# Attention first pass: interleaving the next group's transpose with the q/k projection, and two sets of router columns in PSUM

A Trainium2 kernel in raw Bass, reviewed for correctness before it was run.

## The reference

~~~python
import numpy as np
import jax
import jax.numpy as jnp
def _softmax(x, axis=-1):
    return jax.nn.softmax(x, axis=axis)
def _gelu(x):
    return jax.nn.gelu(x, approximate=True)
def _silu(x):
    return jax.nn.silu(x)
def _sigmoid(x):
    return jax.nn.sigmoid(x)
def _layernorm(x, axis=-1, eps=1e-05):
    m = jnp.mean(x, axis=axis, keepdims=True)
    v = jnp.var(x, axis=axis, keepdims=True)
    return (x - m) / jnp.sqrt(v + eps)
def _scatter_add(tgt, idx, src, axis=0):
    return tgt.at[idx].add(src)
def _segment_sum(src, seg, n):
    return jax.ops.segment_sum(src, seg, n)
kernel_name = 'mk_macaron_d1_jaxref_r4_9f8d67'
def setup_inputs(seed: int=0):
    np.random.seed(seed)
    _w = jnp.asarray
    def _L0_attn_setup():
        import math
        import jax, jax.numpy as jnp
        import numpy as np
        N_HEAD = 16
        def _rope_cos_sin(l, head_dim):
            scale = jnp.arange(0, head_dim, 2, dtype=jnp.float32)[:head_dim // 2]
            freqs = 1.0 / 10000.0 ** scale
            angles = jnp.arange(l, dtype=jnp.float32)[:, None] * freqs[None, :]
            return (jnp.cos(angles), jnp.sin(angles))
        def _rope_apply(x, cos, sin):
            b, l, h, hd = x.shape
            xp = x.astype(jnp.float32).reshape(b, l, h, hd // 2, 2)
            xr, xi = (xp[..., 0], xp[..., 1])
            c = cos[None, :, None, :]
            s = sin[None, :, None, :]
            out_r = xr * c - xi * s
            out_i = xr * s + xi * c
            out = jnp.stack([out_r, out_i], axis=-1).reshape(b, l, h, hd)
            return out.astype(x.dtype)
        key = jax.random.key(seed)
        ks = jax.random.split(key, 9)
        b, l, d = (2, 512, 256)
        sc = 1.0 / math.sqrt(d)
        inp = {'x': jax.random.normal(ks[0], (b, l, d), dtype=jnp.float32), 'Wq': jax.random.normal(ks[1], (d, d), dtype=jnp.float32) * sc, 'bq': jnp.zeros((d,), dtype=jnp.float32), 'Wk': jax.random.normal(ks[2], (d, d), dtype=jnp.float32) * sc, 'bk': jnp.zeros((d,), dtype=jnp.float32), 'Wv': jax.random.normal(ks[3], (d, d), dtype=jnp.float32) * sc, 'bv': jnp.zeros((d,), dtype=jnp.float32), 'Wo': jax.random.normal(ks[4], (d, d), dtype=jnp.float32) * sc, 'bo': jnp.zeros((d,), dtype=jnp.float32)}
        return inp
    _L0_attn_in = _L0_attn_setup()
    def _L0_ffn_setup():
        import jax, jax.numpy as jnp
        import numpy as np
        B, S, H, E, I, K = (2, 512, 256, 8, 256, 2)
        ALPHA, LIMIT = (1.702, 7.0)
        key = jax.random.key(seed)
        ks = jax.random.split(key, 5)
        sc = 0.02
        return {'hidden_states': jax.random.normal(ks[0], (B, S, H), jnp.float32), 'router_weight': jax.random.normal(ks[1], (H, E), jnp.float32) * sc, 'gate_up_proj': jax.random.normal(ks[2], (E, H, 2 * I), jnp.float32) * sc, 'gate_up_proj_bias': jnp.zeros((E, 2 * I), jnp.float32), 'down_proj': jax.random.normal(ks[3], (E, I, H), jnp.float32) * sc, 'down_proj_bias': jnp.zeros((E, H), jnp.float32)}
    _L0_ffn_in = _L0_ffn_setup()
    _d = {'L0_attn_x': _L0_attn_in['x'], 'L0_attn_Wq': _L0_attn_in['Wq'], 'L0_attn_bq': _L0_attn_in['bq'], 'L0_attn_Wk': _L0_attn_in['Wk'], 'L0_attn_bk': _L0_attn_in['bk'], 'L0_attn_Wv': _L0_attn_in['Wv'], 'L0_attn_bv': _L0_attn_in['bv'], 'L0_attn_Wo': _L0_attn_in['Wo'], 'L0_attn_bo': _L0_attn_in['bo'], 'L0_ffn_router_weight': _L0_ffn_in['router_weight'], 'L0_ffn_gate_up_proj': _L0_ffn_in['gate_up_proj'], 'L0_ffn_gate_up_proj_bias': _L0_ffn_in['gate_up_proj_bias'], 'L0_ffn_down_proj': _L0_ffn_in['down_proj'], 'L0_ffn_down_proj_bias': _L0_ffn_in['down_proj_bias']}
    _x0 = _d['L0_attn_x']
    _d['L0_attn_x'] = jax.random.normal(jax.random.fold_in(jax.random.key(seed), 1), (1, 4096, 256), dtype=_x0.dtype)
    del _x0
    return _d
def reference(L0_attn_x, L0_attn_Wq, L0_attn_bq, L0_attn_Wk, L0_attn_bk, L0_attn_Wv, L0_attn_bv, L0_attn_Wo, L0_attn_bo, L0_ffn_router_weight, L0_ffn_gate_up_proj, L0_ffn_gate_up_proj_bias, L0_ffn_down_proj, L0_ffn_down_proj_bias):
    def _L0_attn_ref(x, Wq, bq, Wk, bk, Wv, bv, Wo, bo):
        import math
        import jax, jax.numpy as jnp
        import numpy as np
        N_HEAD = 16
        def _rope_cos_sin(l, head_dim):
            scale = jnp.arange(0, head_dim, 2, dtype=jnp.float32)[:head_dim // 2]
            freqs = 1.0 / 10000.0 ** scale
            angles = jnp.arange(l, dtype=jnp.float32)[:, None] * freqs[None, :]
            return (jnp.cos(angles), jnp.sin(angles))
        def _rope_apply(x, cos, sin):
            b, l, h, hd = x.shape
            xp = x.astype(jnp.float32).reshape(b, l, h, hd // 2, 2)
            xr, xi = (xp[..., 0], xp[..., 1])
            c = cos[None, :, None, :]
            s = sin[None, :, None, :]
            out_r = xr * c - xi * s
            out_i = xr * s + xi * c
            out = jnp.stack([out_r, out_i], axis=-1).reshape(b, l, h, hd)
            return out.astype(x.dtype)
        b, l, d = x.shape
        h = N_HEAD
        hd = d // h
        q = (x @ Wq + bq).reshape(b, l, h, hd)
        k = (x @ Wk + bk).reshape(b, l, h, hd)
        v = (x @ Wv + bv).reshape(b, l, h, hd)
        cos, sin = _rope_cos_sin(l, hd)
        q = _rope_apply(q, cos, sin)
        k = _rope_apply(k, cos, sin)
        score = jnp.einsum('blhd,bmhd->bhlm', q, k) / math.sqrt(hd)
        ctx = jnp.einsum('bhlm,bmhd->blhd', score, v).reshape(b, l, d)
        return ctx @ Wo + bo
    def _L0_ffn_ref(hidden_states, router_weight, gate_up_proj, gate_up_proj_bias, down_proj, down_proj_bias):
        import jax, jax.numpy as jnp
        import numpy as np
        B, S, H, E, I, K = (2, 512, 256, 8, 256, 2)
        ALPHA, LIMIT = (1.702, 7.0)
        Bt, St, Ht = hidden_states.shape
        x = hidden_states.reshape(-1, Ht)
        T = x.shape[0]
        logits = x @ router_weight
        top_vals, top_idx = jax.lax.top_k(logits, K)
        scores = jax.nn.softmax(top_vals, axis=-1)
        w = jnp.zeros((T, E), x.dtype).at[jnp.arange(T)[:, None], top_idx].set(scores)
        gu = jnp.einsum('th,ehf->tef', x, gate_up_proj) + gate_up_proj_bias
        gate = gu[..., ::2]
        up = gu[..., 1::2]
        gate = jnp.minimum(gate, LIMIT)
        up = jnp.clip(up, -LIMIT, LIMIT)
        glu = gate * jax.nn.sigmoid(gate * ALPHA)
        act = (up + 1.0) * glu
        down = jnp.einsum('tei,eih->teh', act, down_proj) + down_proj_bias
        out = jnp.einsum('te,teh->th', w, down)
        return out.reshape(Bt, St, Ht)
    x = L0_attn_x
    x = x + 0.5 * _L0_ffn_ref(_layernorm(x, axis=-1), L0_ffn_router_weight, L0_ffn_gate_up_proj, L0_ffn_gate_up_proj_bias, L0_ffn_down_proj, L0_ffn_down_proj_bias)
    x = x + _L0_attn_ref(_layernorm(x, axis=-1), L0_attn_Wq, L0_attn_bq, L0_attn_Wk, L0_attn_bk, L0_attn_Wv, L0_attn_bv, L0_attn_Wo, L0_attn_bo)
    x = x + 0.5 * _L0_ffn_ref(_layernorm(x, axis=-1), L0_ffn_router_weight, L0_ffn_gate_up_proj, L0_ffn_gate_up_proj_bias, L0_ffn_down_proj, L0_ffn_down_proj_bias)
    return x
_drawn_inputs = setup_inputs
def setup_inputs(seed=0):
    import zlib
    import numpy as np
    out = dict(_drawn_inputs(seed))
    spreads = {'L0_attn_bq': (0.0, 0.1),
     'L0_attn_bk': (0.0, 0.1),
     'L0_attn_bv': (0.0, 0.1),
     'L0_attn_bo': (0.0, 0.8),
     'L0_ffn_gate_up_proj_bias': (0.0, 0.685),
     'L0_ffn_down_proj_bias': (0.0, 0.1)}
    factors = {}
    for name, (base, spread) in spreads.items():
        noise = np.random.default_rng([zlib.crc32(name.encode()), seed]).standard_normal(out[name].shape)
        drawn = base * np.exp(spread * noise) if base else spread * noise
        out[name] = jnp.asarray(drawn.astype(out[name].dtype))
    for name, factor in factors.items():
        out[name] = (out[name] * factor).astype(out[name].dtype)
    return out
~~~

## The kernel before

This version passed the check below.

Parts that the change does not touch are left out, as marked.

~~~python
from contextlib import ExitStack
import concourse.bass as bass
from concourse import mybir
ALU = mybir.AluOpType
ACT = mybir.ActivationFunctionType
AX = mybir.AxisListType
F32 = mybir.dt.float32
F32R = mybir.dt.float32r
BF16 = mybir.dt.bfloat16
I32 = mybir.dt.int32
U32 = mybir.dt.uint32
P = 128
T, H = 4096, 256
NT = T // P
NG = NT // 2
KC = H // P
E, I = 8, 256
F = 2 * I
TOPK = 2
HEADS, HD = 16, 16
ROT = 5
NQ = TOPK * NT
NS = T * TOPK // P + E
NP = NS // 2
FULL = T * TOPK // P + E - 1
RING = 4
QC = 8
QK = QC // 2
NQC = NQ // QC
PAD = 16
LIMIT, ALPHA = 7.0, 1.702
EPS = 1e-5
GLU_LIMIT = 6.9999536
MASKED = -3.0e38
SKIP = 16384.0
WEIGHTS_AT = {2: 0, 5: 1, 8: 2, 11: 3, 14: 4}
LOADS_AT = {5: 2, 8: 3, 11: 4, 14: 5}
C_ID, C_UP, C_BLK = 0, P, 2 * P
C_COS = 3 * P
C_SIN = C_COS + NT
C_P = C_SIN + NT * ROT
C_EPS = C_P + 2
C_E = C_EPS + 1
NCONST = C_E + E
NB = H + E
Q32, Q64 = 32, 64
WORK = 8192
def halves(s):
    return min(2, FULL - 2 * s) if isinstance(s, int) else 2
def wait(eng, sem, n):
    if not (isinstance(n, int) and n <= 0):
        eng.wait_ge(sem, n)
# ... lines 53 to 98 left out
def build(nc, x, Wq, bq, Wk, bk, Wv, bv, Wo, bo, Wr, Wup, bup, Wdn, bdn, consts, out):
    ctx = ExitStack()
    def sb(name, shape, dt):
        return ctx.enter_context(nc.sbuf_tensor(name, shape, dt))
    def sem(name):
        return ctx.enter_context(nc.semaphore(name))
    def scratch(name, shape, dt=F32):
        return nc.dram_tensor(name, shape, dt).ap()
    with ctx:
# ... lines 108 to 146 left out
        ps = ctx.enter_context(nc.psum_tensor("ps", [P, 8, 512], F32))
        ident = cst[:, C_ID:C_ID + P]
        def area(at, *shape, dt=F32):
            n = 1
            for d in shape:
                n *= d
            words = n // 2 if dt is BF16 else n
            assert at + words <= WORK
            v = work[:, at:at + words]
            if dt is not F32:
                v = v.bitcast(dt)
            names = "abcd"[:len(shape)]
# ... lines 159 to 219 left out
        class Layer(Norm):
            def __init__(self, n):
# ... lines 222 to 237 left out
                self.y_ps, self.y_sb = s("y_ps"), s("y_sb")
                self.y_loaded = [s(f"y_loaded_{j}") for j in range(4 if n else 2)]
                self.y_used = s("y_used")
        L = [Layer(0), Layer(1)]
        A = Norm(2)
# ... lines 243 to 248 left out
        q_T, q_hi, q_lo, o_ps, x_done = sem("q_T"), sem("q_hi"), sem("q_lo"), sem("o_ps"), sem("x_done")
        pre_ps, pre_done = sem("pre_ps"), sem("pre_done")
        out_stored = sem("out_stored")
        block = ctx.enter_context(nc.Block())
# ... lines 253 to 256 left out
        def spread(l, g, b):
            return sd_all[:, bass.ds(g * 2, 2)] if l is A else small[:, 8 + 2 * b:10 + 2 * b]
        def inverse_of(l, g, b, u=None):
            if l is L[1]:
                return inv_all[:, bass.ds(g * 2, 2)] if u is None else inv_all[:, bass.ds(g * 2 + u, 1)]
            return small[:, 12 + 2 * b:14 + 2 * b] if u is None else small[:, 12 + 2 * b + u:13 + 2 * b + u]
        def pair(v, g):
            return v[:, bass.ds(g * 2, 2)]
# ... lines 265 to 438 left out
        def _(act):
# ... lines 440 to 484 left out
            for g in range(NG):
                if g + 1 < NG:
                    k = (g + 1) % 4
                    wait(act, L[0].xn_stored[k], 16 * ((g + 1) // 4))
                    normalise(L[0], xn_f[k], g + 1, k % 2)
                norm_step(L[0], g, g % 2, first=g == 0)
# ... lines 491 to 524 left out
                        nc.scalar.activation(expert[:, :], ps[0:1, 5, 0:NS], ACT.Copy).then_inc(l.names, 1)
                    if n == 0 and ch == 2:
                        bias_row(7, 1)
                    if n == 0 and ch in (3, 4):
                        high_up(7, 1, ch - 3)
                    if n == 0 and ch == 5:
                        high_down(7, 1)
            def experts(l):
                def x_hi(s, b):
                    act.wait_ge(l.x_T, s + 1)
                    n = halves(s)
                    nc.scalar.activation(xT[0][:, b, 0:n],
                                         ps[:, b, :].rearrange("p (u c t) -> p u c t", u=2, c=KC)[:, 0:n], ACT.Copy).then_inc(l.x_hi, 1)
                def a_hi(s, b):
                    act.wait_ge(l.a_T, s + 1)
                    wait(act, l.y_ps, s - 1)
                    n = halves(s)
                    nc.scalar.activation(aTb[b][0][:, 0:n],
                                         ps[:, 6, :].rearrange("p (u c t) -> p u c t", u=2, c=KC)[:, 0:n], ACT.Copy).then_inc(l.a_hi, 1)
                def half_glu(s, b, u):
                    if u == 0:
                        wait(act, l.act, s - 1)
                    act.wait_ge(l.gu, s * 2 + u + 1)
                    nc.scalar.activation(glu[:, b, u, :],
                                         ps[:, 2 + 2 * b + u, :].rearrange("p (f c) -> p f c", c=2)[:, :, 0],
                                         ACT.Gelu_apprx_sigmoid).then_inc(l.glu, 1)
                def y_out(s, k, rounds):
                    act.wait_ge(l.y_ps, s + 1)
                    wait(act, l.scattered[k], 32 * rounds)
                    act.wait_ge(l.x_lo, s + 1)
                    for u in range(halves(s)):
                        ins = nc.scalar.activation(ysb[:, k, u, :], ps[:, 7, u * H:(u + 1) * H], ACT.Copy,
                                                   scale=slot_gate[:, k, u:u + 1])
                    ins.then_inc(l.y_sb, 1)
                def step(s, d, it):
                    b = (1 + d) % 2
                    if not (isinstance(s, int) and s + 1 >= NP):
                        x_hi(s + 1, 1 - b)
                    half_glu(s, b, 0)
                    if halves(s) == 2:
                        half_glu(s, b, 1)
                    a_hi(s - 1, 1 - b)
                    if not (isinstance(s, int) and s < 2):
                        y_out(s - 2, (d + 3) % RING, it - (d == 0))
                x_hi(0, 0)
                half_glu(0, 0, 0)
                x_hi(1, 1)
                half_glu(0, 0, 1)
                def body(it):
                    for d in range(RING):
                        step(it * RING + 1 + d, d, it)
                body(0)
                body(1)
                with act.Fori(2, (NP - 1) // RING) as it:
                    body(it)
                for s in range((NP - 1) // RING * RING + 1, NP):
                    step(s, (s - 1) % RING, (s - 1) // RING)
                y_out(NP - 2, (NP - 2) % RING, (NP - 2) // RING)
                a_hi(NP - 1, 1)
                y_out(NP - 1, (NP - 1) % RING, (NP - 1) // RING)
            gates(0)
            experts(L[0])
            act.wait_ge(qk_folded, 1)
            nc.scalar.activation(qk_w[0][:, :, :], qk_raw, ACT.Copy).then_inc(qk_hi, 1)
            def xT_high(g, b):
                act.wait_ge(A.x_T, g + 1)
                nc.scalar.activation(xT[0][:, b], ps[:, b, :].rearrange("p (u c t) -> p u c t", u=2, c=KC),
                                     ACT.Copy).then_inc(A.x_hi, 1)
            def qk_out(g, b, k):
                wait(act, q_stored[b], 16 * k)
                wait(act, k_lo, g - 1)
                for u in range(2):
                    act.wait_ge(qk_ps, g * 2 + u + 1)
                    ins = nc.scalar.activation(qk[:, b, u, :], ps[:, 2 + 2 * b + u, :], ACT.Copy)
                ins.then_inc(qk_sb, 1)
            def xn_high(g, j):
                wait(act, g_used, g - 1)
                nc.scalar.activation(xn1[0][:, j % 2, :, 0:H], xn_a[:, j], ACT.Copy).then_inc(xn_hi, 1)
            def scale_cos(g, b):
                act.wait_ge(qk_sb, g + 1)
                for u in range(2):
                    w = qk[:, b, u, :].rearrange("p (h j c) -> p h j c", j=HD // 2, c=2)
                    ins = nc.scalar.activation(w[:, :, 0, :], w[:, :, 0, :], ACT.Copy,
                                               scale=cst[:, bass.ds(g * 2 + (C_COS + u), 1)])
                ins.then_inc(rot_cos, 1)
            def store_q(g, b):
                act.dma_start(pair(q_dram, g), qk[:, b, :, 0:H]).then_inc(q_stored[b], 16)
            def k_high(g, b):
                act.wait_ge(rot_done, g + 1)
                wait(act, g_used, g)
                nc.scalar.activation(aT[0].rearrange("p u c k -> p u (c k)"), qk[:, b, :, H:2 * H],
                                     ACT.Copy).then_inc(k_hi, 1)
            def first_pass(g, j, it):
                b, static = j % 2, isinstance(g, int)
                if not (static and g >= NG):
                    wait(act, xn_lo, g - 3)
                    normalise(A, xn_a[:, j], g, b, first=1)
                if not (static and g < 2):
                    xn_high(g - 2, (j + 2) % 4)
                    scale_cos(g - 2, b)
                if not (static and not 1 <= g <= NG):
                    qk_out(g - 1, 1 - b, it * 2 + (j - 1) // 2)
                if not (static and g >= NG):
                    xT_high(g, b)
                if not (static and g >= NG - 1):
                    sqrt_var(A, 1 - b, g + 1)
                if not (static and g < 2):
                    k_high(g - 2, b)
                    store_q(g - 2, b)
            sqrt_var(A, 0, 0)
            stages(act, first_pass)
            first_pass(NG, NG % 4, NG // 4)
            act.wait_ge(mid_pe, 1)
            nc.scalar.activation(woT, ps[:, 0, :].rearrange("p (c v) -> p c v", c=KC), ACT.Copy).then_inc(mid_act, 1)
            first_pass(NG + 1, (NG + 1) % 4, (NG + 1) // 4)
            def q_high(g, b):
                act.wait_ge(q_T, g + 1)
                nc.scalar.activation(xT[0][:, b], ps[:, 2 + b, :].rearrange("p (u c t) -> p u c t", u=2, c=KC),
                                     ACT.Copy).then_inc(q_hi, 1)
            q_high(0, 0)
            q_high(1, 1)
            act.wait_ge(mid_pe, 4)
            nc.scalar.activation(qk_w[0][:, :, 0:NB], ps[:, 4:6, 0:NB], ACT.Copy).then_inc(mid_act, 1)
            q_high(2, 0)
            sqrt_var(L[1], 0, 0)
            def second_pass(g, j, it):
                b = j % 2
                static = isinstance(g, int)
                wait(act, L[1].xn_stored[j], 16 * it)
                normalise(L[1], xn_r[j], g, b)
                if not (static and g + 3 >= NG):
                    q_high(g + 3, 1 - b)
                act.wait_ge(L[1].xn, g + 1)
                act.dma_start(pair(xn_v[1], g)[:, :, 0:H - 1], xn_r[j][:, :, 1:H]).then_inc(L[1].xn_stored[j], 16)
                if not (static and g == NG - 1):
                    sqrt_var(L[1], 1 - b, g + 1)
            stages(act, second_pass)
            gates(1)
            experts(L[1])
        @block.tensor
        def _(pe):
            def transpose4(bank, src, n=2):
                for u in range(n):
                    for c in range(KC):
                        k = (u * KC + c) * P
                        ins = nc.tensor.transpose(ps[:, bank, k:k + P], src[:, u, c * P:(c + 1) * P], ident)
                return ins
            def bias(out, e, n):
                nc.tensor.matmul(out, select[:, bass.ds(e, 1), :].rearrange("p a m -> p (a m)"), biases[:, 0:n],
                                 start=True, stop=False)
            def product(out, st_hi, st_lo, mv_hi, mv_lo, stop, start=False):
                nc.tensor.matmul(out, st_hi, mv_hi, start=start, stop=False)
                nc.tensor.matmul(out, st_hi, mv_lo, start=False, stop=False)
                return nc.tensor.matmul(out, st_lo, mv_hi, start=False, stop=stop)
            pe.wait_ge(consts_loaded, 16)
            pe.wait_ge(consts_made, 1)
            pe.wait_ge(router_loaded, 32)
            def xn_transpose(l, g, j):
                pe.wait_ge(l.xn, g + 1)
                transpose4(j % 2, xn_f[j]).then_inc(l.xn_T, 1)
            def logits(l, g, b):
                pe.wait_ge(l.xn_Tsb, g + 1)
                for u in range(2):
                    for c in range(KC):
                        ins = nc.tensor.matmul(ps[:, 6 + b, u * E:(u + 1) * E], xTf[:, b, u, c, :],
                                               wr[:, c, :], start=(c == 0), stop=(c == KC - 1))
                ins.then_inc(l.logits, 1)
            def layer_norm_loop(l):
                xn_transpose(l, 0, 0)
                def step(g, j, it):
                    if not (isinstance(g, int) and g == NG - 1):
                        xn_transpose(l, g + 1, (j + 1) % 4)
# ... lines 697 to 718 left out
            def experts(l):
                pe.wait_ge(l.routed, 1)
                pe.wait_ge(raw_lo, E)
                pe.wait_ge(raw_hi, E)
                pe.wait_ge(l.ones_in, 1)
                def load_names(s, k):
                    pe.load(names[k], expert[0:1, bass.ds(s * 2, 2)])
                def named(k):
                    return [pe.snap(r, min_val=0, max_val=E - 1) for r in names[k]]
                def x_transpose(s, b, k, rounds):
                    pe.wait_ge(l.gathered[k], 32 * rounds + 16 * halves(s))
                    transpose4(b, xg[:, k], halves(s)).then_inc(l.x_T, 1)
                def up(s, b, u, e):
                    if u == 0:
                        pe.wait_ge(l.x_lo, s + 1)
                    o = ps[:, 2 + 2 * b + u, :]
                    for c in range(KC):
                        ins = product(o, xT[0][:, b, u, c, :], xT[1][:, b, u, c, :], up_w[0][:, c, bass.ds(e, 1), :],
                                      up_w[1][:, c, bass.ds(e, 1), :], c == KC - 1, start=c == 0)
                    ins.then_inc(l.gu, 1)
                def a_transpose(s, b):
                    pe.wait_ge(l.act, s + 1)
                    wait(pe, l.a_lo, s)
                    transpose4(6, act_v[:, b], halves(s)).then_inc(l.a_T, 1)
                def down(s, b, e):
                    pe.wait_ge(l.a_lo, s + 1)
                    wait(pe, l.y_sb, s)
                    for u in range(halves(s)):
                        o = ps[:, 7, u * H:(u + 1) * H]
                        bias(o, e[u], H)
                        for c in range(KC):
                            ins = product(o, aTb[b][0][:, u, c, :], aTb[b][1][:, u, c, :],
                                          dn_w[0][:, c, bass.ds(e[u], 1), :], dn_w[1][:, c, bass.ds(e[u], 1), :],
                                          c == KC - 1)
                    ins.then_inc(l.y_ps, 1)
                def step(s, d, it):
                    b, last = (1 + d) % 2, isinstance(s, int) and s + 1 >= NP
                    if not last:
                        x_transpose(s + 1, 1 - b, (d + 2) % RING, it + (d + 2) // RING)
                    e = named((d + 1) % RING)
                    up(s, b, 0, e[0])
                    if not last:
                        load_names(s + 1, (d + 2) % RING)
                    if halves(s) == 2:
                        up(s, b, 1, e[1])
                    a_transpose(s - 1, 1 - b)
                    if not (isinstance(s, int) and s < 2):
                        down(s - 2, b, named((d + 3) % RING))
                load_names(0, 0)
                load_names(1, 1)
                x_transpose(0, 0, 0, 0)
                e = named(0)
                up(0, 0, 0, e[0])
                x_transpose(1, 1, 1, 0)
                up(0, 0, 1, e[1])
                pe.wait_ge(bias_split, 1)
                def body(it):
                    for d in range(RING):
                        step(it * RING + 1 + d, d, it)
                repeat(pe, (NP - 1) // RING, body)
                for s in range((NP - 1) // RING * RING + 1, NP):
                    step(s, (s - 1) % RING, (s - 1) // RING)
                down(NP - 2, 0, named((NP - 2) % RING))
                a_transpose(NP - 1, 1)
                down(NP - 1, 1, named((NP - 1) % RING))
            layer_norm_loop(L[0])
            route(L[0])
            experts(L[0])
            def a_in(g, j):
                pe.wait_ge(A.xn, g + 1)
                transpose4(j % 2, xn_a[:, j]).then_inc(A.x_T, 1)
            def project(g, b):
                for u in range(2):
                    o = ps[:, 2 + 2 * b + u, :]
                    if u == 0:
                        pe.wait_ge(A.x_lo, g + 1)
                        wait(pe, pre_done, g)
                    for c in range(KC):
                        hi, lo = xT[0][:, b, u, c, :], xT[1][:, b, u, c, :]
                        ins = product(o, hi, lo, qk_w[0][:, c, :], qk_w[1][:, c, :], c == KC - 1, start=c == 0)
                        if c == KC - 1:
                            ins.then_inc(qk_ps, 1)
                        router = ps[:, 7, u * 2 * E:(u + 1) * 2 * E]
                        nc.tensor.matmul(router, hi, wr_parts[:, c, :], start=c == 0, stop=False)
                        ins = nc.tensor.matmul(router, lo, wr_parts[:, c, :], start=False, stop=c == KC - 1)
                ins.then_inc(pre_ps, 1)
            def clear_sums():
                for c in range(KC):
                    nc.tensor.matmul(ps[:, 6, c * H:(c + 1) * H], no_weights, biases[:, 0:H], start=True, stop=False,
                                     skip_group_check=True)
            def key_sums(g, b, last=False):
                pe.wait_ge(xn_lo, g + 1)
                pe.wait_ge(k_lo, g + 1)
                for u in range(2):
                    k_u = [t[:, u].rearrange("p c k -> p (c k)") for t in aT]
                    for c in range(KC):
                        o = ps[:, 6, c * H:(c + 1) * H]
                        hi, lo = [t[:, b, u, c * P:(c + 1) * P] for t in xn1]
                        nc.tensor.matmul(o, hi, k_u[0], start=False, stop=False, skip_group_check=True)
                        nc.tensor.matmul(o, hi, k_u[1], start=False, stop=False, skip_group_check=True)
                        ins = nc.tensor.matmul(o, lo, k_u[0], start=False, stop=last and u == 1, skip_group_check=True)
                ins.then_inc(g_used, 1)
            def first_pass(g, j, it):
                static = isinstance(g, int)
                if not (static and not 1 <= g <= NG):
                    project(g - 1, (j + 1) % 2)
                if not (static and g >= NG):
                    a_in(g, j)
                if not (static and g < 3):
                    if static and g == 3:
                        clear_sums()
                    key_sums(g - 3, (j + 1) % 2, last=static and g == NG + 2)
            pe.wait_ge(qk_hi, 1)
            pe.wait_ge(qk_lo, 1)
            stages(pe, first_pass)
            first_pass(NG, NG % 4, NG // 4)
            pe.wait_ge(out_w_loaded, 80)
            for c in range(KC):
                for a in range(KC):
                    k = (c * KC + a) * P
                    nc.tensor.transpose(ps[:, 0, k:k + P], wo[:, a, c * P:(c + 1) * P], ident)
            for c in range(KC):
                ins = nc.tensor.matmul(ps[:, 1, 0:E], share, wr_fold[:, c, :], start=c == 0, stop=c == KC - 1)
            ins.then_inc(mid_pe, 1)
            first_pass(NG + 1, (NG + 1) % 4, (NG + 1) // 4)
            pe.wait_ge(mid_act, 1)
            pe.wait_ge(mid_dve, 1)
            for a in range(KC):
                for c in range(KC):
                    nc.tensor.matmul(ps[:, 1, (1 + a) * E:(2 + a) * E], woT[:, c, a * P:(a + 1) * P], wr_mid[:, c, :],
                                     start=c == 0, stop=c == KC - 1)
            for c in range(KC):
                ins = nc.tensor.matmul(ps[:, 1, 3 * E:4 * E], bo_wide[:, c, :], wr_mid[:, c, :], start=c == 0,
                                       stop=c == KC - 1)
            ins.then_inc(mid_pe, 1)
            first_pass(NG + 2, (NG + 2) % 4, (NG + 2) // 4)
            def q_transpose(g, j, k):
                pe.wait_ge(q_loaded[j], 16 * (k + 1))
                transpose4(2 + j % 2, qin[:, j]).then_inc(q_T, 1)
            q_transpose(0, 0, 0)
            pe.wait_ge(mid_dve, 2)
            for a in range(KC):
                for c in range(KC):
                    ins = nc.tensor.matmul(ps[:, 1, a * P:(a + 1) * P], wv[:, c, a * P:(a + 1) * P],
                                           gT[:, c, a * P:(a + 1) * P], start=(c == 0), stop=(c == KC - 1))
            ins.then_inc(mid_pe, 1)
            q_transpose(1, 1, 0)
            pe.wait_ge(mid_dve, 3)
            for a in range(KC):
                ins = nc.tensor.matmul(ps[:, 4 + a, 0:NB], sT[:, a, :], wo[:, a, :], start=True, stop=True)
            ins.then_inc(mid_pe, 1)
            def attend(g, b):
                for u in range(2):
                    o = ps[:, 4 + 2 * b + u, 0:NB]
                    if u == 0:
                        wait(pe, x_done, g - 1)
                    bias(o, E, NB)
                    if u == 0:
                        pe.wait_ge(q_lo, g + 1)
                    for a in range(KC):
                        ins = product(o, xT[0][:, b, u, a, :], xT[1][:, b, u, a, :], qk_w[0][:, a, 0:NB],
                                      qk_w[1][:, a, 0:NB], a == KC - 1)
                ins.then_inc(o_ps, 1)
            pe.wait_ge(m_lo, 1)
            attend(0, 0)
            q_transpose(2, 2, 0)
            attend(1, 1)
            l = L[1]
            def second_pass(g, j, it):
                b, static = j % 2, isinstance(g, int)
                if not (static and g + 3 >= NG):
                    q_transpose(g + 3, (j + 3) % 4, it + (j + 3) // 4)
                if not (static and g + 2 >= NG):
                    attend(g + 2, b)
            stages(pe, second_pass)
            route(l)
            experts(l)
        @block.vector
        def _(dve):
# ... lines 898 to 946 left out
            def scale_and_shift(l, g, b):
                wait(dve, l.xn, g - 1)
                st.need(inverse(l, g, b))
                v.scalar_tensor_tensor(out=small[:, 2 * b:2 + 2 * b], in0=moment(b, 0), scalar=-1.0,
# ... lines 951 to 1077 left out
            def experts(l):
# ... lines 1079 to 1094 left out
                def clip(s, b, u):
                    if u == 0:
                        wait(dve, l.act, s)
                    dve.wait_ge(l.glu, s * 2 + u + 1)
                    return v.tensor_scalar(upv[:, u, :],
                                           ps[:, 2 + 2 * b + u, :].rearrange("p (f c) -> p f c", c=2)[:, :, 1],
                                           1.0 - LIMIT, 1.0 + LIMIT, ALU.max, ALU.min)
                def activate(s, b, between=None):
                    n = halves(s)
                    ins = clip(s, b, 0)
                    if between is not None:
                        between()
                    if n == 2:
                        ins = clip(s, b, 1)
# ... lines 1109 to 1116 left out
                        x_lo(s + 1, 1 - b, (d + 2) % RING)
                    activate(s, b)
                    a_lo(s - 1, 1 - b)
                def body(it):
                    for d in range(RING):
                        step(it * RING + 1 + d, d)
                st.loop((NP - 1) // RING, RING, body)
                if l is L[0]:
                    dve.wait_ge(qk_loaded, 16 * 9)
                    fold_rows(qk_raw, first_row[:, 0, :]).then_inc(qk_folded, 1)
                for s in range((NP - 1) // RING * RING + 1, NP):
                    step(s, (s - 1) % RING)
                a_lo(NP - 1, 1)
            def combine(l, g, j, k, between=None):
                dve.wait_ge(l.y_loaded[j], 16 * (k + 1))
                def add(c):
                    return v.tensor_tensor(pair(xs, g), pair(xs, g), ybuf[:, j, :, c, :], ALU.add)
                first = st.mark(add(0))
                if between is not None:
                    between()
                st.need(first)
                add(1).then_inc(l.y_used, 1)
            route(0)
            experts(L[0])
            def xT_low(g, b):
                dve.wait_ge(A.x_hi, g + 1)
                v.tensor_tensor(xT[1][:, b], ps[:, b, :].rearrange("p (u c t) -> p u c t", u=2, c=KC),
                                xT[0][:, b].bitcast(F32), ALU.subtract).then_inc(A.x_lo, 1)
            def rotate(g, b):
                dve.wait_ge(qk_sb, g + 1)
                wait(dve, rot_done, g)
                w = ps[:, 2 + 2 * b:4 + 2 * b, :].rearrange("p u (h j c) -> p u h j c", j=HD // 2, c=2)
                sin = cst[:, bass.ds(g * 2 * ROT + C_SIN, 2 * ROT)].rearrange("p (u j) -> p u j", u=2)[
                    :, :, None, :].to_broadcast([P, 2, 2 * HEADS, ROT])
                v.tensor_tensor(rotr, w[:, :, :, 0:ROT, 1], sin, ALU.mult)
                v.tensor_tensor(roti, w[:, :, :, 0:ROT, 0], sin, ALU.mult).then_inc(rot_parts, 1)
            def rotate_whole(g, b):
                dve.wait_ge(qk_sb, g + 1)
                dve.wait_ge(rot_done, g)
                dve.wait_ge(rot_cos, g + 1)
                w = ps[:, 2 + 2 * b:4 + 2 * b, :].rearrange("p u (h j c) -> p u h j c", j=HD // 2, c=2)
                sin = cst[:, bass.ds(g * 2 * ROT + C_SIN, 2 * ROT)].rearrange("p (u j) -> p u j", u=2)[
                    :, :, None, :].to_broadcast([P, 2, 2 * HEADS, ROT])
                v.tensor_tensor(rotr, w[:, :, :, 0:ROT, 1], sin, ALU.mult)
                st.done(v.tensor_tensor(roti, w[:, :, :, 0:ROT, 0], sin, ALU.mult))
                t = qk[:, b].rearrange("p u (h j c) -> p u h j c", j=HD // 2, c=2)
                r, i = t[:, :, :, 0:ROT, 0], t[:, :, :, 0:ROT, 1]
                v.tensor_tensor(r, r, rotr, ALU.subtract)
                v.tensor_tensor(i, i, roti, ALU.add).then_inc(rot_done, 1)
            def key_low(g, b):
                dve.wait_ge(k_hi, g + 1)
                v.tensor_tensor(aT[1].rearrange("p u c k -> p u (c k)"), qk[:, b, :, H:2 * H],
                                aT[0].rearrange("p u c k -> p u (c k)").bitcast(F32), ALU.subtract).then_inc(k_lo, 1)
            def first_pass(g, j, it):
                b, static = j % 2, isinstance(g, int)
                scale_and_shift(A, g, b)
                def turn():
                    if not (static and g < 2):
                        rotate(g - 2, b)
                if not (static and g == NG - 1):
                    combine(L[0], g + 1, 1 - b, it * 2 + (j + 1) // 2, turn)
                else:
                    turn()
                if not (static and g == NG - 1):
                    dve.wait_ge(L[0].y_used, g + 2)
                    moments(A, g + 1, 1 - b)
                xT_low(g, b)
                if not (static and g < 1):
                    router_out(g - 1)
            def router_out(g):
                dve.wait_ge(pre_ps, g + 1)
                parts = ps[:, 7, 0:4 * E].rearrange("p (u k e) -> p u e k", u=2, k=2)
                v.tensor_reduce(pair(logit, g), parts, AX.X, ALU.add).then_inc(pre_done, 1)
            combine(L[0], 0, 0, 0)
            dve.wait_ge(L[0].y_used, 1)
            v.memset(xn_a[:, :, :, 0:1], 1.0)
            moments(A, 0, 0)
            dve.wait_ge(qk_lo, 1)
            v.memset(share, 1.0 / H)
            v.memset(no_weights, 0.0)
            st.stages(12, first_pass)
            router_out(NG - 1)
            rotate_whole(NG - 2, 0)
            dve.wait_ge(out_w_loaded, 80)
            v.tensor_copy(bo_wide, bo_col[:, :, None].to_broadcast([P, KC, P]))
            key_low(NG - 2, 0)
            dve.wait_ge(mid_pe, 1)
            v.tensor_tensor(wr_mid[:, :, :], wr_fold[:, :, :], ps[:, 1, None, 0:E].to_broadcast([P, KC, E]),
                            ALU.subtract).then_inc(mid_dve, 1)
            rotate_whole(NG - 1, 1)
            key_low(NG - 1, 1)
            fold_rows(wv, first_row[:, 1, 0:H])
            dve.wait_ge(mid_pe, 2)
            v.tensor_copy(wo[:, :, H:NB], ps[:, 1, E:3 * E].rearrange("p (a e) -> p a e", a=KC))
            lg = logit[:, :, :]
            st.done(v.tensor_tensor(lg, lg, sd_all[:, :, None].to_broadcast([P, NT, E]), ALU.mult))
            v.tensor_tensor(lg, lg, ps[:, 1, None, 3 * E:4 * E].to_broadcast([P, NT, E]), ALU.add)
            def q_low(g, b):
                dve.wait_ge(q_hi, g + 1)
                v.tensor_tensor(xT[1][:, b], ps[:, 2 + b, :].rearrange("p (u c t) -> p u c t", u=2, c=KC),
                                xT[0][:, b].bitcast(F32), ALU.subtract).then_inc(q_lo, 1)
            dve.wait_ge(g_used, NG)
            v.tensor_copy(gT.rearrange("p c k -> p (c k)"), ps[:, 6, :]).then_inc(mid_dve, 1)
            dve.wait_ge(mid_pe, 3)
            v.tensor_tensor(sT, ps[:, 1, 0:KC * P].rearrange("p (a k) -> p a k", a=KC),
                            cst[:, None, C_BLK:C_BLK + P].to_broadcast([P, KC, P]), ALU.mult).then_inc(mid_dve, 1)
            q_low(0, 0)
            q_low(1, 1)
            dve.wait_ge(mid_act, 2)
            v.tensor_tensor(qk_w[1][:, :, 0:NB], ps[:, 4:6, 0:NB],
                            qk_w[0][:, :, 0:NB].bitcast(F32), ALU.subtract).then_inc(m_lo, 1)
            dve.wait_ge(m_lo, 1)
            v.engine_nop().then_inc(mid_dve, 1)
            l1 = L[1]
            def add_out(g, b):
                dve.wait_ge(o_ps, g + 1)
                xr = pair(xs, g)
                v.tensor_tensor(xr, xr, ps[:, 4 + 2 * b:6 + 2 * b, 0:H], ALU.add)
                v.tensor_tensor(pair(logit, g), pair(logit, g), ps[:, 4 + 2 * b:6 + 2 * b, H:NB],
                                ALU.add).then_inc(x_done, 1)
            def second_pass(g, j, it):
                b, static = j % 2, isinstance(g, int)
                scale_and_shift(l1, g, b)
                if not (static and g + 1 >= NG):
                    add_out(g + 1, 1 - b)
                if not (static and g + 1 >= NG):
                    dve.wait_ge(x_done, g + 2)
                    moments(l1, g + 1, 1 - b)
                if not (static and g + 3 >= NG):
                    q_low(g + 3, 1 - b)
            add_out(0, 0)
            dve.wait_ge(x_done, 1)
            moments(l1, 0, 0)
            q_low(2, 0)
            st.stages(8, second_pass)
            route(1)
            experts(l1)
            def last_body(it):
                for j in range(4):
                    combine(l1, it * 4 + j, j, it)
            st.loop(NG // 4, 4, last_body)
_INS = ["L0_attn_x", "L0_attn_Wq", "L0_attn_bq", "L0_attn_Wk", "L0_attn_bk", "L0_attn_Wv", "L0_attn_bv",
        "L0_attn_Wo", "L0_attn_bo", "L0_ffn_router_weight", "L0_ffn_gate_up_proj", "L0_ffn_gate_up_proj_bias",
        "L0_ffn_down_proj", "L0_ffn_down_proj_bias"]
def constants():
    import numpy as np
    c = np.zeros((P, NCONST), np.float32)
    c[:, C_ID:C_ID + P] = np.eye(P)
    c[:, C_UP:C_UP + P] = np.triu(np.ones((P, P)), 1)
    c[:, C_BLK:C_BLK + P] = np.kron(np.eye(P // HD), np.ones((HD, HD))) / np.sqrt(HD)
# ... lines 1267 to 1277 left out
def kernel(**inputs):
# ... lines 1279 to 1284 left out
    args = [nc.dram_tensor(name, a.shape, mybir.dt.from_np(a.dtype), kind="ExternalInput").ap()
            for name, a in arrays.items()]
    out = nc.dram_tensor("out", (1, T, H), F32, kind="ExternalOutput").ap()
# ... lines 1288 to 1291 left out
~~~

## The change

The change shortens the chain between the tensor, scalar and vector engines in the attention first pass. The transposes of the next group are issued between the two halves of the current projection, and the scalar engine evacuates them between its two `qk_out` copies, so `xT_high` and `xT_low` overlap with the second half of `project`. The router partial products get two alternating sets of columns in bank 7, chosen by group parity. The projection then waits only for the router reduction of two groups back.

~~~diff
--- before.py
+++ after.py
@@ -589,12 +589,14 @@
             def xT_high(g, b):
                 act.wait_ge(A.x_T, g + 1)
                 nc.scalar.activation(xT[0][:, b], ps[:, b, :].rearrange("p (u c t) -> p u c t", u=2, c=KC),
                                      ACT.Copy).then_inc(A.x_hi, 1)
-            def qk_out(g, b, k):
+            def qk_out(g, b, k, between):
                 wait(act, q_stored[b], 16 * k)
                 wait(act, k_lo, g - 1)
                 for u in range(2):
+                    if u == 1:
+                        between()
                     act.wait_ge(qk_ps, g * 2 + u + 1)
                     ins = nc.scalar.activation(qk[:, b, u, :], ps[:, 2 + 2 * b + u, :], ACT.Copy)
                 ins.then_inc(qk_sb, 1)
             def xn_high(g, j):
@@ -621,12 +623,15 @@
                     normalise(A, xn_a[:, j], g, b, first=1)
                 if not (static and g < 2):
                     xn_high(g - 2, (j + 2) % 4)
                     scale_cos(g - 2, b)
+                def high():
+                    if not (static and g >= NG):
+                        xT_high(g, b)
                 if not (static and not 1 <= g <= NG):
-                    qk_out(g - 1, 1 - b, it * 2 + (j - 1) // 2)
-                if not (static and g >= NG):
-                    xT_high(g, b)
+                    qk_out(g - 1, 1 - b, it * 2 + (j - 1) // 2, high)
+                else:
+                    high()
                 if not (static and g >= NG - 1):
                     sqrt_var(A, 1 - b, g + 1)
                 if not (static and g < 2):
                     k_high(g - 2, b)
@@ -786,20 +791,22 @@
             experts(L[0])
             def a_in(g, j):
                 pe.wait_ge(A.xn, g + 1)
                 transpose4(j % 2, xn_a[:, j]).then_inc(A.x_T, 1)
-            def project(g, b):
+            def project(g, b, between=None):
                 for u in range(2):
+                    if u == 1 and between is not None:
+                        between()
                     o = ps[:, 2 + 2 * b + u, :]
                     if u == 0:
                         pe.wait_ge(A.x_lo, g + 1)
-                        wait(pe, pre_done, g)
+                        wait(pe, pre_done, g - 1)
                     for c in range(KC):
                         hi, lo = xT[0][:, b, u, c, :], xT[1][:, b, u, c, :]
                         ins = product(o, hi, lo, qk_w[0][:, c, :], qk_w[1][:, c, :], c == KC - 1, start=c == 0)
                         if c == KC - 1:
                             ins.then_inc(qk_ps, 1)
-                        router = ps[:, 7, u * 2 * E:(u + 1) * 2 * E]
+                        router = ps[:, 7, (2 * b + u) * 2 * E:(2 * b + u + 1) * 2 * E]
                         nc.tensor.matmul(router, hi, wr_parts[:, c, :], start=c == 0, stop=False)
                         ins = nc.tensor.matmul(router, lo, wr_parts[:, c, :], start=False, stop=c == KC - 1)
                 ins.then_inc(pre_ps, 1)
             def clear_sums():
@@ -819,12 +826,15 @@
                         ins = nc.tensor.matmul(o, lo, k_u[0], start=False, stop=last and u == 1, skip_group_check=True)
                 ins.then_inc(g_used, 1)
             def first_pass(g, j, it):
                 static = isinstance(g, int)
+                def turn():
+                    if not (static and g >= NG):
+                        a_in(g, j)
                 if not (static and not 1 <= g <= NG):
-                    project(g - 1, (j + 1) % 2)
-                if not (static and g >= NG):
-                    a_in(g, j)
+                    project(g - 1, (j + 1) % 2, turn)
+                else:
+                    turn()
                 if not (static and g < 3):
                     if static and g == 3:
                         clear_sums()
                     key_sums(g - 3, (j + 1) % 2, last=static and g == NG + 2)
@@ -1181,12 +1191,12 @@
                     dve.wait_ge(L[0].y_used, g + 2)
                     moments(A, g + 1, 1 - b)
                 xT_low(g, b)
                 if not (static and g < 1):
-                    router_out(g - 1)
-            def router_out(g):
+                    router_out(g - 1, 1 - b)
+            def router_out(g, b):
                 dve.wait_ge(pre_ps, g + 1)
-                parts = ps[:, 7, 0:4 * E].rearrange("p (u k e) -> p u e k", u=2, k=2)
+                parts = ps[:, 7, b * 4 * E:(b + 1) * 4 * E].rearrange("p (u k e) -> p u e k", u=2, k=2)
                 v.tensor_reduce(pair(logit, g), parts, AX.X, ALU.add).then_inc(pre_done, 1)
             combine(L[0], 0, 0, 0)
             dve.wait_ge(L[0].y_used, 1)
             v.memset(xn_a[:, :, :, 0:1], 1.0)
@@ -1194,9 +1204,9 @@
             dve.wait_ge(qk_lo, 1)
             v.memset(share, 1.0 / H)
             v.memset(no_weights, 0.0)
             st.stages(12, first_pass)
-            router_out(NG - 1)
+            router_out(NG - 1, 1)
             rotate_whole(NG - 2, 0)
             dve.wait_ge(out_w_loaded, 80)
             v.tensor_copy(bo_wide, bo_col[:, :, None].to_broadcast([P, KC, P]))
             key_low(NG - 2, 0)
~~~

## The check

The check is the build for the chip, then a run in the instruction-level simulator with its race detector on. The run must end, and the outputs must be finite and agree with the reference within bounds. The ways it can end:

A. it passes
B. a data race: two accesses to the same memory (SBUF, PSUM or DRAM) that nothing orders, a PSUM bank conflict among them
C. a semaphore race: a wait that different increments can meet, or an increment or clear that is not ordered with a wait and can change what the wait sees
D. deadlock or hang: instructions wait on each other for ever, whether the build finds the cycle, the simulator stops, or the run times out
E. NaN or inf turns up in an output or on the way
F. wrong values: finite, but they differ from the reference by more than the check allows
G. a read of memory that was never written or still holds another tile's data, or an access out of bounds
H. the build refuses the kernel: no space, an operand or instruction that the hardware rules do not allow, or a check of the builder such as low-precision accumulation
I. the chip stops the program with an error

## The review, before the run

**Deadlock.** The new orders match.
- PE runs `project(g-1)` u=0, `a_in(g)`, then u=1. ACT runs `qk_out(g-1)` u=0, `xT_high(g)`, then u=1.
- `a_in(g)` needs `A.xn >= g+1`, which comes from `normalise` at the head of ACT's trip g. Its statistics come from DVE's `scale_and_shift(g)`, which needs nothing later than the trip before, `pre_ps >= g-1` among other signals. No cycle.
- Ends: g=0 takes both `else` branches. For g=NG and above, `turn` and `high` do nothing. Increment totals are unchanged.

**Banks 0/1.** `a_in(g)` overwrites the bank last read by `xT_low(g-2)`. `project(g-2)` already waited for `x_lo >= g-1`. Safe.

**xT.** `xT_high(g)` and `xT_low(g)` now run during `project(g-1)` u=1, but that reads the other parity. The same parity was last read by `project(g-2)`, earlier on PE than the transposes that raise `A.x_T`. Safe.

**Banks 2–5.** `project(g)` overwrites what `rotate(g-2)` read. That read precedes `xT_low(g)` on DVE, and PE waits for `x_lo >= g+1`. Safe.

**Bank 7, by bytes.** E=8, so parity 0 uses columns 0–31 and parity 1 uses 32–63. `router_out(g - 1, 1 - b)` and the final `router_out(NG - 1, 1)` choose the right half. Reuse of a half needs `router_out(g-2)`, and `wait(pe, pre_done, g - 1)` gives exactly that. A start flag clears written-bits across the bank but not data, and no other group is open there. Values are right.

**Bank 7, by bank: least trust.** Both halves lie in the first 256 bytes of one 2 KiB bank, on all 128 partitions. The Trainium skill's PSUM page says two engines on the same bank and quadrant at once collide even at disjoint columns, and that guarding must be by bank. The old `wait(pe, pre_done, g)` kept PE out of bank 7 until the previous reduction finished.

Take g=5:
- `project(5)` u=0 writes columns 32–47. It waits for `A.x_lo >= 6` and `pre_done >= 4`.
- `x_lo` reaches 6 at `xT_low(5)`. In that DVE trip `router_out(4, 0)` comes after `xT_low(5)`, and its increment takes `pre_done` to 5, so neither wait covers it.
- PE's work between `project(4)` and `project(5)` is `key_sums(2)`, which waits for `xn_lo >= 3` and `k_lo >= 3`. Those concern group 2.
- In the other direction, `router_out(4)` waits only for `pre_ps >= 5`, the end of `project(4)`.

So the DVE read of bank 7 and the u=0 router matmuls of `project(5)` have no order. The u=1 matmuls are ordered: `a_in(6)` needs `normalise(6)`, hence `scale_and_shift(6)`, which follows `router_out(4)` on DVE. The hole first appears at `project(1)` against `router_out(0)`, where `pre_done >= 0` is no wait at all.

Timing may often hide it: three 512-column products precede the first router matmul, and the reduction is small. A detector working from semaphore order would not accept that as ordering.

The rest of the kernel separates engines by bank. Logits alternate over `6 + b`. `rotate` waits for `qk_sb` although it reads only PSUM and constants. `clip` waits for `l.glu` before reading the other columns of ACT's bank.

**Semaphores, shapes, numerics.** Each touched semaphore keeps its single producing engine. Column slices fit and are written before they are read. Arithmetic is unchanged.

Chances: A 23%, B 70%, C 1%, D 2%, E 0.5%, F 1.5%, G 0.5%, H 1%, I 0.5%.

Forecast: B

## The result

The version failed with a data race.

~~~text
PsumBankConflict: PSUM bank conflict (core 0): DVE READ(ps) and the earlier PE WRITE(ps) both use PSUM bank 7, partitions 0-31, and nothing orders them: the earlier instruction is PE instruction #1440 and engine DVE is only synchronized with PE instructions through #1430. Two engines may not access one 2048-byte PSUM bank within the same 32-partition quadrant at the same time, reads included and whether or not their bytes overlap (here partitions 0-127 on PE and 0-127 on DVE): the bank is one single-ported RAM per partition and the hardware does not arbitrate. On trn2 the NEFF runs to completion and NRT reports TRAINIUM_NC_ERROR_TYPE_PSUM_COLLISION (NRT_EXEC_COMPLETED_WITH_ERR, code 1004), a colliding read can return corrupted data and a colliding Activation or DVE write is mostly dropped; measured for every pairing of a PE write, an Activation read or write and a DVE read or write in one block, clean across quadrants and across banks. Order the two with a semaphore wait, or put them on different banks. (neuron-cc's scheduler fences such pairs, in a pass concourse does not run; Tile serializes the accesses to each PSUM bank.)
Prior Instruction I-4921 :  PE Matmult out=[dt.float32@ps_set+3616:[[4096, 128], [1, 16]]] in=[dt.float32r@wr_parts_set+16:[[32, 128], [1, 16]], dt.float32r@xT_lo_set+640:[[1024, 128], [1, 128]]] start_tensor_calc=False stop_tensor_calc=True tile_size=(128, 128) tile_position=(0, 0) 
Current Instruction I-7981 : DVE TensorReduce wait:S[pre_ps]>=1 out=[dt.float32@logit_set:[[256, 128], [1, 16]]] in=[dt.float32@ps_set+3584:[[4096, 128], [16, 2], [1, 8], [8, 2]]] op=AluOpType.add axis=AxisListType.X  update:S[pre_done]++1
~~~

## The repair

A later version passed the same check. Against the failing version:

~~~diff
--- before.py
+++ after.py
@@ -793,27 +793,29 @@
                 pe.wait_ge(A.xn, g + 1)
                 transpose4(j % 2, xn_a[:, j]).then_inc(A.x_T, 1)
             def project(g, b, between=None):
                 for u in range(2):
                     if u == 1 and between is not None:
                         between()
                     o = ps[:, 2 + 2 * b + u, :]
                     if u == 0:
                         pe.wait_ge(A.x_lo, g + 1)
-                        wait(pe, pre_done, g - 1)
                     for c in range(KC):
-                        hi, lo = xT[0][:, b, u, c, :], xT[1][:, b, u, c, :]
-                        ins = product(o, hi, lo, qk_w[0][:, c, :], qk_w[1][:, c, :], c == KC - 1, start=c == 0)
-                        if c == KC - 1:
-                            ins.then_inc(qk_ps, 1)
-                        router = ps[:, 7, (2 * b + u) * 2 * E:(2 * b + u + 1) * 2 * E]
-                        nc.tensor.matmul(router, hi, wr_parts[:, c, :], start=c == 0, stop=False)
-                        ins = nc.tensor.matmul(router, lo, wr_parts[:, c, :], start=False, stop=c == KC - 1)
+                        ins = product(o, xT[0][:, b, u, c, :], xT[1][:, b, u, c, :], qk_w[0][:, c, :], qk_w[1][:, c, :],
+                                      c == KC - 1, start=c == 0)
+                    ins.then_inc(qk_ps, 1)
+                wait(pe, pre_done, g)
+                for u in range(2):
+                    router = ps[:, 7, u * 2 * E:(u + 1) * 2 * E]
+                    for c in range(KC):
+                        nc.tensor.matmul(router, xT[0][:, b, u, c, :], wr_parts[:, c, :], start=c == 0, stop=False)
+                        ins = nc.tensor.matmul(router, xT[1][:, b, u, c, :], wr_parts[:, c, :], start=False,
+                                               stop=c == KC - 1)
                 ins.then_inc(pre_ps, 1)
             def clear_sums():
                 for c in range(KC):
                     nc.tensor.matmul(ps[:, 6, c * H:(c + 1) * H], no_weights, biases[:, 0:H], start=True, stop=False,
                                      skip_group_check=True)
             def key_sums(g, b, last=False):
                 pe.wait_ge(xn_lo, g + 1)
                 pe.wait_ge(k_lo, g + 1)
                 for u in range(2):
@@ -1186,32 +1188,32 @@
                 if not (static and g == NG - 1):
                     combine(L[0], g + 1, 1 - b, it * 2 + (j + 1) // 2, turn)
                 else:
                     turn()
                 if not (static and g == NG - 1):
                     dve.wait_ge(L[0].y_used, g + 2)
                     moments(A, g + 1, 1 - b)
                 xT_low(g, b)
                 if not (static and g < 1):
-                    router_out(g - 1, 1 - b)
-            def router_out(g, b):
+                    router_out(g - 1)
+            def router_out(g):
                 dve.wait_ge(pre_ps, g + 1)
-                parts = ps[:, 7, b * 4 * E:(b + 1) * 4 * E].rearrange("p (u k e) -> p u e k", u=2, k=2)
+                parts = ps[:, 7, 0:4 * E].rearrange("p (u k e) -> p u e k", u=2, k=2)
                 v.tensor_reduce(pair(logit, g), parts, AX.X, ALU.add).then_inc(pre_done, 1)
             combine(L[0], 0, 0, 0)
             dve.wait_ge(L[0].y_used, 1)
             v.memset(xn_a[:, :, :, 0:1], 1.0)
             moments(A, 0, 0)
             dve.wait_ge(qk_lo, 1)
             v.memset(share, 1.0 / H)
             v.memset(no_weights, 0.0)
             st.stages(12, first_pass)
-            router_out(NG - 1, 1)
+            router_out(NG - 1)
             rotate_whole(NG - 2, 0)
             dve.wait_ge(out_w_loaded, 80)
             v.tensor_copy(bo_wide, bo_col[:, :, None].to_broadcast([P, KC, P]))
             key_low(NG - 2, 0)
             dve.wait_ge(mid_pe, 1)
             v.tensor_tensor(wr_mid[:, :, :], wr_fold[:, :, :], ps[:, 1, None, 0:E].to_broadcast([P, KC, E]),
                             ALU.subtract).then_inc(mid_dve, 1)
             rotate_whole(NG - 1, 1)
             key_low(NG - 1, 1)
~~~

## Which parts matter

Each of these was run through the same check:

- only the part of the repair at lines 802 to 810 (from `wait(pe, pre_done, g - 1)`) of the failing version: passed the check

## Why

The fault is the pair `wait(pe, pre_done, g - 1)` and `router = ps[:, 7, (2 * b + u) * 2 * E:(2 * b + u + 1) * 2 * E]`. The change gave the router products two sets of columns and relaxed the wait to the group that last used the same set. Both sets lie in bank 7 on all 128 partitions, and engines must be kept apart by bank and quadrant, not by column.

The message can be placed exactly.
- The DVE read waits for `pre_ps` to reach 1, so it is `router_out(0, 0)`. Its address 3584 is 7 × 512, column 0 of bank 7.
- The PE write at 3616 is column 32. Its stationary operand at offset 640 is b = 1, u = 0, c = 1. It has no start flag and has the stop flag, so it is the `lo` router matmul that ends u = 0 of an odd group.
- That group is 1, because `project(3)` would need `pre_done` at 2. For `project(1)` the wait is for 0, which `wait` drops.

The events: on DVE, trip 1 of `first_pass` runs `xT_low(1)` and then `router_out(0, 0)`. On PE, `project(1)` runs in trip 2 and waits only for `A.x_lo` at 2, which `xT_low(1)` already gives. The reduction waits for the end of `project(0)`. Nothing orders it against the first half of `project(1)`.

That half is ten matmuls: for each of two c, three products and two router matmuls. The tool has DVE synchronized through #1430 and names #1440. This fits #1430 as the last matmul of `project(0)` and #1440 as the tenth after it.

In the repair, `wait(pe, pre_done, g)` before any router matmul of group g cures the fault. The previous reduction must have raised `pre_done` before PE touches bank 7, and `pre_ps` already orders the other direction. This is real ordering and does not merely silence the check. The router matmuls were moved behind both halves, so the products of the first half need not wait for the reduction. The code shows no need for that move to remove the race. Writing `g` back in the old place should be enough (not run).

The `router_out` lines do not remove the race: the run with only the `project` part passed. They are still needed for the values. With only that part, `project` always writes columns 0–31, while `router_out` for odd groups reads 32–63. By the code, those columns hold what `down(NP - 1, ...)` left in bank 7 during the expert phase: written and finite, but not router products. The passing run therefore shows the race gone and the outputs within bounds; it does not show correct logits. How far the logits or outputs moved is not shown. A reason that fits is that these logits are later added to the attention's share of the logits, which may be far larger; no run tests that.

The evidence does not settle whether the two accesses would overlap in time, nor whether the interleaving of `a_in` and `xT_high` gains speed. That interleaving stays in the repaired version, so it does not by itself cause the race.

## On a chip

Yes, if the two accesses meet in time: the PSUM page of the Trainium skill reports that a matmul write and a VectorE read on one bank and quadrant raise `PSUM_COLLISION` (status 1004) even at disjoint columns, and that colliding reads mostly get wrong data, less of it for smaller footprints. Here that data would go into `logit` and could change the choice of experts. Whether the reduction and the router matmuls would really overlap on a chip is not shown.

## The review in hindsight

The forecast was right, and for the cause the tool reported. The deciding step was to treat bank 7 twice, once by bytes and once by bank. By bytes, `wait(pe, pre_done, g - 1)` was found sufficient. By bank, the review compared the two waits of `project` with the place of `router_out` in the DVE trip, after `xT_low`. It also named the first pair: "The hole first appears at `project(1)` against `router_out(0)`, where `pre_done >= 0` is no wait at all." That is the reported pair.

One step was narrower than it read. "The u=1 matmuls are ordered" was argued through `a_in(6)` for group 5. The argument fails for the last group: `project(NG - 1)` is issued in `first_pass(NG)`, where `turn` does nothing because of `if not (static and g >= NG)`. In that trip, nothing printed orders u = 1 against `router_out(NG - 2, ...)` either. This does not affect the forecast.

The remark that timing may often hide the fault is supported by no run.

## What to carry to other kernels

When a change splits a PSUM buffer into alternating halves and relaxes a wait by one round, check whether the halves lie in different banks or quadrants. Disjoint columns of one bank on the same quadrant still need full ordering between engines, as the PSUM page of the Trainium skill and the message above both say. When a repair is tried in parts, check that writer and reader still name the same columns: a run above passed although, by the code, odd groups read columns that the projection no longer wrote.
